# A shared SBUF region for the attention values and the expert weights, with expert 0's weights prefetched during the last part of phase B

A Trainium2 kernel in raw Bass for eight cores, reviewed for correctness before it was run.

## The reference

~~~python
import numpy as np
import jax
import jax.numpy as jnp
def _softmax(x, axis=-1):
    return jax.nn.softmax(x, axis=axis)
def _gelu(x):
    return jax.nn.gelu(x, approximate=True)
def _silu(x):
    return jax.nn.silu(x)
def _sigmoid(x):
    return jax.nn.sigmoid(x)
def _layernorm(x, axis=-1, eps=1e-5):
    m = jnp.mean(x, axis=axis, keepdims=True)
    v = jnp.var(x, axis=axis, keepdims=True)
    return (x - m) / jnp.sqrt(v + eps)
def _scatter_add(tgt, idx, src, axis=0):
    return tgt.at[idx].add(src)
def _segment_sum(src, seg, n):
    return jax.ops.segment_sum(src, seg, n)
kernel_name = 'mk_seq_postln_d1_jaxref_1024_42eae8'
def setup_inputs(seed: int = 0):
    np.random.seed(seed)
    _w = jnp.asarray
    def _L0_attn_setup():
        import jax, jax.numpy as jnp
        import numpy as np
        _PAIRS = [(0, 1), (0, 2), (0, 3), (1, 2), (1, 3), (2, 3)]
        _J6 = jnp.array([[0, 0, 0, 0, 0, 1], [0, 0, 0, 0, -1, 0], [0, 0, 0, 1, 0, 0], [0, 0, 1, 0, 0, 0], [0, -1, 0, 0, 0, 0], [1, 0, 0, 0, 0, 0]], dtype=jnp.float32)
        def exterior(p1, p2):
            parts = [p1[..., i] * p2[..., j] - p1[..., j] * p2[..., i] for i, j in _PAIRS]
            L = jnp.stack(parts, axis=-1)
            n = jnp.maximum(jnp.linalg.norm(L, axis=-1, keepdims=True), 1e-12)
            return L / n
        key = jax.random.key(seed)
        B, T, D, H = (4, 2048, 1024, 16)
        ks = jax.random.split(key, 10)
        s = 0.02
        return {'x': jax.random.normal(ks[0], (B, T, D), dtype=jnp.float32), 'W1_q': jax.random.normal(ks[1], (2 * D, 4 * H), dtype=jnp.float32) * s, 'W2_q': jax.random.normal(ks[2], (2 * D, 4 * H), dtype=jnp.float32) * s, 'W1_k': jax.random.normal(ks[3], (D, 4 * H), dtype=jnp.float32) * s, 'W2_k': jax.random.normal(ks[4], (D, 4 * H), dtype=jnp.float32) * s, 'W_v': jax.random.normal(ks[5], (D, D), dtype=jnp.float32) * s, 'b_v': jnp.zeros((D,), dtype=jnp.float32), 'W_o': jax.random.normal(ks[6], (D, D), dtype=jnp.float32) * s, 'b_o': jnp.zeros((D,), dtype=jnp.float32)}
    _L0_attn_in = _L0_attn_setup()
    def _L0_ffn_setup():
        import jax, jax.numpy as jnp
        import numpy as np
        TOP_K = 2
        EPS = 1e-20
        def _moe(x, w_router, w_gate, w_up, w_down):
            B, S, D = x.shape
            E = w_router.shape[1]
            xf = x.reshape(-1, D)
            T = xf.shape[0]
            scores = jax.nn.softmax(xf @ w_router, axis=-1)
            topk_w, topk_idx = jax.lax.top_k(scores, TOP_K)
            topk_w = topk_w / (jnp.sum(topk_w, axis=-1, keepdims=True) + EPS)
            comb = jnp.zeros((T, E), dtype=xf.dtype).at[jnp.arange(T)[:, None], topk_idx].set(topk_w)
            g = jnp.einsum('td,edh->eth', xf, w_gate)
            u = jnp.einsum('td,edh->eth', xf, w_up)
            h = jax.nn.silu(g) * u
            out_e = jnp.einsum('eth,ehd->etd', h, w_down)
            y = jnp.einsum('etd,te->td', out_e, comb)
            return y.reshape(B, S, D)
        key = jax.random.key(seed)
        ks = jax.random.split(key, 5)
        B, S, D, E, H = (2, 2048, 1024, 8, 1408)
        sd = 1.0 / np.sqrt(D)
        sh = 1.0 / np.sqrt(H)
        return {'x': jax.random.normal(ks[0], (B, S, D), dtype=jnp.float32), 'w_router': jax.random.normal(ks[1], (D, E), dtype=jnp.float32) * sd, 'w_gate': jax.random.normal(ks[2], (E, D, H), dtype=jnp.float32) * sd, 'w_up': jax.random.normal(ks[3], (E, D, H), dtype=jnp.float32) * sd, 'w_down': jax.random.normal(ks[4], (E, H, D), dtype=jnp.float32) * sh}
    _L0_ffn_in = _L0_ffn_setup()
    _d = {
        "L0_attn_x": _L0_attn_in["x"],
        "L0_attn_W1_q": _L0_attn_in["W1_q"],
        "L0_attn_W2_q": _L0_attn_in["W2_q"],
        "L0_attn_W1_k": _L0_attn_in["W1_k"],
        "L0_attn_W2_k": _L0_attn_in["W2_k"],
        "L0_attn_W_v": _L0_attn_in["W_v"],
        "L0_attn_b_v": _L0_attn_in["b_v"],
        "L0_attn_W_o": _L0_attn_in["W_o"],
        "L0_attn_b_o": _L0_attn_in["b_o"],
        "L0_ffn_w_router": _L0_ffn_in["w_router"],
        "L0_ffn_w_gate": _L0_ffn_in["w_gate"],
        "L0_ffn_w_up": _L0_ffn_in["w_up"],
        "L0_ffn_w_down": _L0_ffn_in["w_down"],
    }
    _x0 = _d["L0_attn_x"]
    _d["L0_attn_x"] = jax.random.normal(jax.random.fold_in(jax.random.key(seed), 1), (4, 4096, 1024), dtype=_x0.dtype)
    del _x0
    return _d
def reference(L0_attn_x, L0_attn_W1_q, L0_attn_W2_q, L0_attn_W1_k, L0_attn_W2_k, L0_attn_W_v, L0_attn_b_v, L0_attn_W_o, L0_attn_b_o, L0_ffn_w_router, L0_ffn_w_gate, L0_ffn_w_up, L0_ffn_w_down):
    def _L0_attn_ref(x, W1_q, W2_q, W1_k, W2_k, W_v, b_v, W_o, b_o):
        import jax, jax.numpy as jnp
        import numpy as np
        _PAIRS = [(0, 1), (0, 2), (0, 3), (1, 2), (1, 3), (2, 3)]
        _J6 = jnp.array([[0, 0, 0, 0, 0, 1], [0, 0, 0, 0, -1, 0], [0, 0, 0, 1, 0, 0], [0, 0, 1, 0, 0, 0], [0, -1, 0, 0, 0, 0], [1, 0, 0, 0, 0, 0]], dtype=jnp.float32)
        def exterior(p1, p2):
            parts = [p1[..., i] * p2[..., j] - p1[..., j] * p2[..., i] for i, j in _PAIRS]
            L = jnp.stack(parts, axis=-1)
            n = jnp.maximum(jnp.linalg.norm(L, axis=-1, keepdims=True), 1e-12)
            return L / n
        B, T, D = x.shape
        H = W1_k.shape[1] // 4
        d_head = D // H
        scale = 6.0 ** (-0.5)
        x_prev = jnp.concatenate([jnp.zeros((B, 1, D), dtype=x.dtype), x[:, :-1]], axis=1)
        x_bigram = jnp.concatenate([x, x_prev], axis=-1)
        q1 = (x_bigram @ W1_q).reshape(B, T, H, 4)
        q2 = (x_bigram @ W2_q).reshape(B, T, H, 4)
        L_q = exterior(q1, q2)
        k1 = (x @ W1_k).reshape(B, T, H, 4)
        k2 = (x @ W2_k).reshape(B, T, H, 4)
        L_k = exterior(k1, k2)
        JL_k = L_k @ _J6.T
        attn = jnp.einsum('bqhc,bkhc->bhqk', L_q, JL_k) * scale
        causal = jnp.tril(jnp.ones((T, T), dtype=bool))
        attn = jnp.where(causal, attn, -jnp.inf)
        attn = jax.nn.softmax(attn, axis=-1)
        v = (x @ W_v + b_v).reshape(B, T, H, d_head)
        out = jnp.einsum('bhqk,bkhd->bqhd', attn, v).reshape(B, T, D)
        return out @ W_o + b_o
    def _L0_ffn_ref(x, w_router, w_gate, w_up, w_down):
        import jax, jax.numpy as jnp
        import numpy as np
        TOP_K = 2
        EPS = 1e-20
        def _moe(x, w_router, w_gate, w_up, w_down):
            B, S, D = x.shape
            E = w_router.shape[1]
            xf = x.reshape(-1, D)
            T = xf.shape[0]
            scores = jax.nn.softmax(xf @ w_router, axis=-1)
            topk_w, topk_idx = jax.lax.top_k(scores, TOP_K)
            topk_w = topk_w / (jnp.sum(topk_w, axis=-1, keepdims=True) + EPS)
            comb = jnp.zeros((T, E), dtype=xf.dtype).at[jnp.arange(T)[:, None], topk_idx].set(topk_w)
            g = jnp.einsum('td,edh->eth', xf, w_gate)
            u = jnp.einsum('td,edh->eth', xf, w_up)
            h = jax.nn.silu(g) * u
            out_e = jnp.einsum('eth,ehd->etd', h, w_down)
            y = jnp.einsum('etd,te->td', out_e, comb)
            return y.reshape(B, S, D)
        return _moe(x, w_router, w_gate, w_up, w_down)
    x = L0_attn_x
    x = _layernorm(x + _L0_attn_ref(x, L0_attn_W1_q, L0_attn_W2_q, L0_attn_W1_k, L0_attn_W2_k, L0_attn_W_v, L0_attn_b_v, L0_attn_W_o, L0_attn_b_o), axis=-1)
    x = _layernorm(x + _L0_ffn_ref(x, L0_ffn_w_router, L0_ffn_w_gate, L0_ffn_w_up, L0_ffn_w_down), axis=-1)
    return x
~~~

## The kernel before

This version passed the check below.

Parts that the change does not touch are left out, as marked.

~~~python
from contextlib import ExitStack
import numpy as np
import ml_dtypes
import concourse.bass as bass
import concourse.mybir as mybir
from concourse.bass_utils import run_bass_kernel_spmd
F32 = mybir.dt.float32
I32 = mybir.dt.int32
U16 = mybir.dt.uint16
U32 = mybir.dt.uint32
BF16 = mybir.dt.bfloat16
AF = mybir.ActivationFunctionType
ALU = mybir.AluOpType
AX = mybir.AxisListType
B, T, D, H, DH, C6 = 4, 4096, 1024, 16, 64, 6
NKT = 32
NSLOT = 16
NG = 4
HFF = 1408
NE = 8
NHC = 11
CAP = 576
HALF = CAP // 2
SLOT_TILES = [(0, 128), (128, 128), (256, 128), (384, 128), (512, 64)]
SLOT_ROWS = NE * CAP
ROW = D + 8
NOWHERE = 8192.0
SCALE = float(6.0 ** -0.5)
JSIGN = [1.0, -1.0, 1.0, 1.0, -1.0, 1.0]
TILES_A = [0, 3, 4, 7, 8, 11, 12, 15, 16, 19, 20, 23, 24, 27, 28, 31]
TILES_B = [1, 2, 5, 6, 9, 10, 13, 14, 17, 18, 21, 22, 25, 26, 29, 30]
def kmax(g):
    return 8 * g + 8
def build_program():
    nc = bass.Bass("TRN2", target_bir_lowering=False)
    xt_h = nc.dram_tensor("x_t", [128, NSLOT, 8, 257], F32, kind="ExternalInput").ap()
    xq_h = nc.dram_tensor("xq", [NSLOT * 128, D], F32, kind="ExternalInput").ap()
    masks_h = nc.dram_tensor("masks", [128, NSLOT, 2, 128], BF16, kind="ExternalInput").ap()
    ident_h = nc.dram_tensor("ident_hbm", [128, 128], F32, kind="ExternalInput").ap()
    wkq_h = nc.dram_tensor("w_kq", [128, 8, 384], F32, kind="ExternalInput").ap()
    wv_h = nc.dram_tensor("W_v", [128, 8, D], F32, kind="ExternalInput").ap()
    bvt_h = nc.dram_tensor("b_v_t", [128, 8, 128], F32, kind="ExternalInput").ap()
    signs_h = nc.dram_tensor("signs", [128, H // 2], F32, kind="ExternalInput").ap()
    wo_h = nc.dram_tensor("W_o", [D, D], F32, kind="ExternalInput").ap()
    bob_h = nc.dram_tensor("b_o_b", [128, D], F32, kind="ExternalInput").ap()
    wr_h = nc.dram_tensor("w_router", [D, NE], F32, kind="ExternalInput").ap()
    wgu_h = nc.dram_tensor("w_gate_up", [NE, 128, NHC, 2, 8, 128], F32, kind="ExternalInput").ap()
    wd_h = nc.dram_tensor("w_down", [NE, 128, NHC, D], F32, kind="ExternalInput").ap()
    tri_h = nc.dram_tensor("tri", [128, 256], BF16, kind="ExternalInput").ap()
    slot0_h = nc.dram_tensor("slot0", [128, NE], F32, kind="ExternalInput").ap()
    xs_h = nc.dram_tensor("x_slots", [SLOT_ROWS, ROW], U16, kind="Internal").ap()
    xr_h = nc.dram_tensor("x_rows", [NSLOT * 128, D], BF16, kind="Internal").ap()
    own_h = nc.dram_tensor("own_slot", [128, 5 * NE], F32, kind="ExternalInput").ap()
    tok_h = nc.dram_tensor("own_token", [128, NSLOT], F32, kind="ExternalInput").ap()
    out_h = nc.dram_tensor("out_q", [NSLOT * 128, D], F32, kind="ExternalOutput").ap()
    with ExitStack() as st0:
        sb = lambda *a: st0.enter_context(nc.sbuf_tensor(*a))
        sem = lambda n: st0.enter_context(nc.semaphore(n))
        ident = sb("ident", [128, 128], BF16)
        comb_t = sb("comb", [128, NSLOT, NE], F32)
        rtr_f = sb("rtr_f", [128, 8, NE], F32)
        rtr = sb("rtr", [128, 8, 2 * NE], BF16)
        epsb = sb("epsb", [128, 1], F32)
        tri = sb("tri_sb", [128, 256], BF16)
        slot0 = sb("slot0_sb", [128, NE], F32)
        signs = sb("signs_sb", [128, H // 2], F32)
        slots = sb("slots", [128, NSLOT, 2], U32)
        own_slot = sb("own_sb", [128, 5 * NE], F32)
        tok = sb("tok_sb", [128, NSLOT], F32)
        most = sb("most", [128, 1], I32)
        with ExitStack() as st1:
            sb1 = lambda *a: st1.enter_context(nc.sbuf_tensor(*a))
            Vb = sb1("Vb", [128, NKT, H // 2, 3 * DH], BF16)
            masks = sb1("masks_sb", [128, NSLOT, 2, 128], BF16)
            wo_sb = sb1("wo_sb", [128, 8, D], BF16)
            bob = sb1("bob", [128, D], F32)
            attnT = [sb1("attnT%d" % i, [128, 8, 512], BF16) for i in range(2)]
            bvt = attnT[1][:, 0:2, :].rearrange("p a (b c) -> p (a b) c", c=128)
            JLKT = sb1("JLKT", [128, NKT * 128], BF16)
            LQT = sb1("LQT", [128, NSLOT * 128], BF16)
            with ExitStack() as stA:
                phase_a(nc, stA, sem, xt_h, ident_h, wkq_h, wv_h, wr_h, tri_h, slot0_h, own_h, tok_h, signs_h, masks_h, wo_h, bob_h, bvt_h,
                        xs_h, ident, rtr_f, rtr, epsb, tri, slot0, own_slot, tok, signs, masks, wo_sb, bob, bvt, Vb, JLKT, LQT)
            with ExitStack() as stB:
                phase_b(nc, stB, sem, xq_h, masks, wo_sb, bob, bvt, attnT, signs, ident, xr_h, comb_t,
                        rtr, epsb, tri, slot0, tok, slots, most, xs_h, Vb, JLKT, LQT)
        fullest = nc.values_load(most[0:1, 0:1])
        with nc.If(fullest <= CAP):
            with ExitStack() as stS:
                routed_experts(nc, stS, sem, wgu_h, wd_h, out_h, xs_h, xr_h, ident, own_slot, epsb)
        with nc.Else():
            with ExitStack() as stD:
                dense_experts(nc, stD, sem, wgu_h, wd_h, out_h, xr_h, ident, comb_t, epsb)
    return nc
def phase_a(nc, st, sem, xt_h, ident_h, wkq_h, wv_h, wr_h, tri_h, slot0_h, own_h, tok_h, signs_h, masks_h, wo_h, bob_h, bvt_h,
            xs_h, ident, rtr_f, rtr, epsb, tri, slot0, own_slot, tok, signs, masks, wo_sb, bob, bvt, Vb, JLKT, LQT):
    sb = lambda *a: st.enter_context(nc.sbuf_tensor(*a))
    ps = lambda *a: st.enter_context(nc.psum_tensor(*a))
    wv = sb("wv", [128, 8, D], BF16)
    wkq = sb("wkq", [128, 8, 384], BF16)
    xt = [sb("xt%d" % i, [128, 8, 257], BF16) for i in range(3)]
    kq = sb("kq", [128, 3 * H, 2, 4], F32)
# ... lines 103 to 130 left out
    def v_room(kt):
        return Vb[:, kt].rearrange("p q (i d) -> p q i d", i=3)[:, :, 0:3:2, :]
    with nc.Block() as blk:
        @blk.gpsimd
        def _(g):
# ... lines 136 to 143 left out
            load_x(2)
            g.dma_start(out=ident[:], in_=ident_h).then_inc(ready, 16)
            g.dma_start(out=rtr_f[:], in_=wr_h.rearrange("(dc p) n -> p dc n", p=128)).then_inc(ready, 16)
            g.dma_start(out=tri[:], in_=tri_h).then_inc(ready, 16)
            g.dma_start(out=slot0[:], in_=slot0_h).then_inc(ready, 16)
            g.dma_start(out=signs[:], in_=signs_h).then_inc(ready, 16)
            g.dma_start(out=own_slot[:], in_=own_h).then_inc(ready, 16)
            g.dma_start(out=tok[:], in_=tok_h).then_inc(ready, 16)
            for j in range(3, NSLOT):
                load_x(j)
# ... lines 154 to 160 left out
        @blk.sync
        def _(sy):
            sy.wait_ge(zeros, 1)
            for n in range(SLOT_ROWS // 128):
                sy.dma_start(out=xs_h[n * 128:(n + 1) * 128, :], in_=zrow[:].bitcast(U16)).then_inc(cleared, 16)
            sy.wait_ge(cleared, 16 * (SLOT_ROWS // 128))
        @blk.tensor
        def _(te):
# ... lines 169 to 209 left out
        def _(v):
# ... lines 211 to 251 left out
            v.memset(lsc[1][:], 0.0)
            v.memset(Vb[:, :, :, DH:2 * DH], 1.0)
            v.drain()
            for j in range(NSLOT):
# ... lines 256 to 260 left out
            v.wait_ge(ready, 16 * 7)
            v.tensor_copy(rtr[:, :, 0:NE], rtr_f[:])
            v.drain()
            v.tensor_tensor(rtr[:, :, NE:2 * NE], rtr_f[:], rtr[:, :, 0:NE], ALU.subtract)
            v.drain()
        @blk.scalar
        def _(s):
# ... lines 268 to 273 left out
            def take_own(j):
                s.wait_ge(own, j + 1)
                s.copy(v_room(2 * j), pV[0][:].rearrange("p (q i d) -> p q i d", i=2, d=DH))
                s.drain().then_inc(v_own, 1)
            def norm(j):
# ... lines 279 to 285 left out
            def take_heads(j):
                s.wait_ge(turned, j + 1)
                s.copy(JLKT[:, 2 * j * 128:(2 * j + 1) * 128], pL[:, 0, :])
                s.copy(JLKT[:, (2 * j + 1) * 128:(2 * j + 2) * 128], pL[:, 2, :])
                s.copy(LQT[:, j * 128:(j + 1) * 128], pL[:, 1, :])
                s.drain().then_inc(heads_done, 1)
            for j in range(NSLOT):
                take_own(j)
                take_kq(j)
                norm(j)
                if j >= 2:
                    take_heads(j - 2)
            take_heads(NSLOT - 2)
            take_heads(NSLOT - 1)
RING = 6
def phase_b(nc, st, sem, xq_h, masks, wo_sb, bob, bvt, attnT, signs, ident, xr_h, comb_t,
            rtr, epsb, tri, slot0, tok, slots, most, xs_h, Vb, JLKT, LQT):
    sb = lambda *a: st.enter_context(nc.sbuf_tensor(*a))
    ps = lambda *a: st.enter_context(nc.psum_tensor(*a))
    LQZ = sb("LQZ", [128, 2, 512], BF16)
    PT = [sb("PT%d" % i, [128, 2, 512], BF16) for i in range(RING)]
    avs = sb("avs", [128, 2, 512], F32)
    inv = sb("inv", [128, 512], F32)
    res = [sb("res%d" % i, [128, D], F32) for i in range(2)]
    acc_t = sb("acc", [128, 4, ROW], BF16)
    tags = acc_t[:, :, D:ROW].bitcast(F32)
    xlo_t = sb("xlo", [128, D], BF16)
    xfT_t = sb("xfT_t", [128, 8, 128], BF16)
# ... lines 314 to 341 left out
    av = sem("av")
    av_out = sem("avo")
    sums = sem("sms")
    inverted = sem("inv")
# ... lines 346 to 377 left out
    STEPS = step(NG, 0, 0)
    LAST = 8 * NG - 1
# ... lines 380 to 382 left out
        return sum(1 for i in range(P + 1) if by_scalar(i))
    def turn(p, kc, g):
        return p // 2, p % 2 * kmax(g) + kc - (7 if p < 2 else 0)
    with nc.Block() as blk:
        @blk.gpsimd
        def _(gq):
            gq.wait_ge(bias_set, 1)
            for g in range(NG):
                for qt in range(4 * g, 4 * g + 4):
                    gq.wait_ge(xq_in[qt % 2], 16 * (qt // 2 + 1))
                    gq.tensor_tensor(res[qt % 2][:], res[qt % 2][:], bob[:], ALU.add)
                    gq.drain().then_inc(resid, 1)
                gq.wait_ge(placed, g + 1)
                for qt in range(4 * g, 4 * g + 4):
                    for j in range(2):
                        gq.indirect_dma_start(
                            out=xs_h, out_offset=bass.IndirectOffsetOnAxis(ap=slots[:, qt, j:j + 1], axis=0),
                            in_=acc_t[:, qt % 4, :].bitcast(U16), in_offset=None,
                            bounds_check=SLOT_ROWS - 1, oob_is_err=False).then_inc(moved, 16)
            gq.wait_ge(moved, 16 * 2 * NSLOT)
        @blk.sync
        def _(sy):
            def keep(qt):
                sy.wait_ge(xf, qt + 1)
                sy.dma_start(out=xr_h[qt * 128:(qt + 1) * 128, :], in_=acc_t[:, qt % 4, 0:D]).then_inc(kept, 16)
            for qt in range(NSLOT):
                if qt >= 2:
                    sy.wait_ge(xf, qt - 1)
                sy.dma_start(out=res[qt % 2][:], in_=xq_h[qt * 128:(qt + 1) * 128, :]).then_inc(xq_in[qt % 2], 16)
                if qt >= 2:
                    keep(qt - 2)
            keep(NSLOT - 2)
            keep(NSLOT - 1)
            sy.wait_ge(kept, 16 * NSLOT)
        @blk.tensor
        def _(te):
            def scores(g, p, kc):
# ... lines 420 to 425 left out
                for i in range(2):
                    half = slice(64 * i, 64 * i + 64)
                    ins = te.matmul(pS[n % 2][:, i, off:512], JLKT[half, kc * 128:(kc + 1) * 128],
                                    LQZ[half, p % 2, off:512], start=True, stop=True, tile_position=(64 * i, 0))
                ins.then_inc(score, 1)
            def attend(g, p, kc):
                n = step(g, p, kc)
                off = first(g, kc)
                if kc >= 8 * g:
                    te.wait_ge(masked, diag(g, p, kc) + 1)
                else:
                    te.wait_ge(expd, n + 1)
                if kc == 0 and n:
                    te.wait_ge(av_out, 8 * g + p)
                for i in range(2):
                    ins = te.matmul(pAV[:, i, off:512], Vb[:, kc, p, 64 * i:64 * i + 128], PT[n % RING][:, i, off:512],
                                    start=(kc == 0), stop=(kc == kmax(g) - 1))
                ins.then_inc(av, 1)
# ... lines 444 to 450 left out
            def project(g, qq, c0, c1):
                room = rooms(g)[qq]
                if c0 == 0:
                    te.wait_ge(attn_done, 8 * (g + 1))
                    if g == NG - 1:
                        te.wait_ge(av_out, 8 * NG)
                    if g < NG - 1 and qq == 0 and g:
                        te.wait_ge(placed, g)
# ... lines 459 to 529 left out
            te.wait_ge(placed, NG)
            te.matmul(pX[:, 32:40], tri[:, 128:256], chosen_sum[:], start=True, stop=True).then_inc(counted, 1)
        @blk.scalar
        def _(s):
# ... lines 534 to 557 left out
            for g in range(NG):
                for p in range(8):
                    P = 8 * g + p
# ... lines 561 to 573 left out
        def _(v):
# ... lines 575 to 588 left out
            def take_av(P):
                v.wait_ge(av, step(P // 8, P % 8, kmax(P // 8) - 1) + 1)
                v.tensor_copy(avs[:, 0, :], pAV[:, 0, :])
                v.tensor_copy(avs[:, 1, :], pAV[:, 1, :])
                v.drain().then_inc(av_out, 1)
            def gather_sums(P):
                v.tensor_copy(inv[0:64, :], avs[64:128, 0, :])
# ... lines 596 to 622 left out
            def normalize(g, qq):
                subtract(g, qq)
                split(g, qq)
            def subtract(g, qq):
                qt = 4 * g + qq
                y1_t = res[qt % 2]
# ... lines 629 to 727 left out
            for g in range(NG):
                for p in range(8):
                    P = 8 * g + p
                    for kc in range(kmax(g)):
# ... lines 732 to 737 left out
                        if kc == 2 and P < LAST:
                            spread_q(P + 1)
                        if P and kc == (6 if by_scalar(P - 1) else 4):
                            scale_heads(P - 1)
                        if P == 0 and kc == 5:
# ... lines 743 to 745 left out
                        if g:
# ... lines 747 to 751 left out
                            if o == 13:
                                subtract(g - 1, qq)
                            if o == 14:
                                split(g - 1, qq)
# ... lines 756 to 776 left out
                take_logits(NG - 1, qq)
            softmax_in(NG - 1)
            choose(NG - 1)
            place(NG - 1)
            v.wait_ge(counted, NG + 1)
            v.reduce_max(one4[:, 0:1], pX[:, 32:40], axis=AX.X)
            v.drain()
            v.tensor_copy(most[:], one4[:, 0:1])
            v.drain()
def dense_experts(nc, st, sem, wgu_h, wd_h, out_h, xr_h, ident, comb_t, epsb):
    sb = lambda *a: st.enter_context(nc.sbuf_tensor(*a))
    ps = lambda *a: st.enter_context(nc.psum_tensor(*a))
    acc_t = sb("dacc", [128, NSLOT, D], BF16)
    xfT = sb("xfT", [128, 8, NSLOT * 128], BF16)
    ht_sb = sb("ht", [128, NHC, NSLOT * 128], BF16)
    wg_sb = sb("wg_sb", [128, NHC * 8, 128], BF16)
    wu_sb = sb("wu_sb", [128, NHC * 8, 128], BF16)
    wd_sb = sb("wd_sb", [128, NHC, 1024], BF16)
    sG = [sb("sG%d" % i, [128, 512], BF16) for i in range(2)]
    xc2 = sb("xc2", [128, D], F32)
    sq2 = sb("sq2", [128, D], F32)
    st2 = sb("st2", [128, 2], F32)
    rstd2 = sb("rstd2", [128, 1], F32)
    rln2 = sb("rln2", [128, 1], F32)
    outst = [sb("outst%d" % i, [128, D], F32) for i in range(2)]
    pG = [ps("pG%d" % i, [128, 512], F32) for i in range(2)]
    pU = [ps("pU%d" % i, [128, 512], F32) for i in range(2)]
    pD = ps("pD", [128, 1024], F32)
    pT3 = ps("pT3", [128, 8, 128], BF16)
    acc_in = sem("dac")
    xf_t = sem("tpd")
    xfT_done = sem("xftd")
    wg_in = sem("wg")
    wu_in = sem("wu")
    wd_in = sem("wd")
    gate = sem("gmm")
    up = sem("umm")
    silu = sem("sg")
    hidden = sem("hm")
    down = sem("dmm")
    added = sem("acc")
    var = sem("ln2")
    rstd = sem("sd2")
    out_set = sem("eo")
    out_st = sem("out")
    PER = 4 * NHC
    with nc.Block() as blk:
        @blk.gpsimd
        def _(g):
            for e in range(NE):
                for hc in range(NHC):
                    if e:
                        g.wait_ge(gate, PER * (e - 1) + 4 * (hc + 1))
                    g.dma_start(out=wg_sb[:, hc * 8:(hc + 1) * 8, :],
                                in_=wgu_h[e, :, hc, 0]).then_inc(wg_in, 16)
                    if e:
                        g.wait_ge(up, PER * (e - 1) + 4 * (hc + 1))
                    g.dma_start(out=wu_sb[:, hc * 8:(hc + 1) * 8, :],
                                in_=wgu_h[e, :, hc, 1]).then_inc(wu_in, 16)
                if e:
                    g.wait_ge(down, NSLOT * e)
                g.dma_start(out=wd_sb[:], in_=wd_h[e]).then_inc(wd_in, 16)
        @blk.tensor
        def _(te):
            te.wait_ge(acc_in, 16)
            for t in range(NSLOT):
                if t:
                    te.wait_ge(xfT_done, t)
                for dc in range(8):
                    ins = te.transpose(pT3[:, dc, :], acc_t[:, t, dc * 128:(dc + 1) * 128], ident[:])
                ins.then_inc(xf_t, 1)
            te.wait_ge(xfT_done, NSLOT)
            for e in range(NE):
                te.wait_ge(wg_in, 16 * NHC * (e + 1))
                for i in range(PER):
                    n = PER * e + i
                    hc, tc, b = i // 4, i % 4, n % 2
                    if n >= 2:
                        te.wait_ge(silu, n - 1)
                    for dc in range(8):
                        ins = te.matmul(pG[b][:], wg_sb[:, hc * 8 + dc, :], xfT[:, dc, tc * 512:(tc + 1) * 512],
                                        start=(dc == 0), stop=(dc == 7))
                    ins.then_inc(gate, 1)
                    te.wait_ge(wu_in, 16 * NHC * (e + 1))
                    if n >= 2:
                        te.wait_ge(hidden, n - 1)
                    for dc in range(8):
                        ins = te.matmul(pU[b][:], wu_sb[:, hc * 8 + dc, :], xfT[:, dc, tc * 512:(tc + 1) * 512],
                                        start=(dc == 0), stop=(dc == 7))
                    ins.then_inc(up, 1)
                te.wait_ge(wd_in, 16 * (e + 1))
                te.wait_ge(hidden, PER * (e + 1))
                for t in range(NSLOT):
                    if NSLOT * e + t:
                        te.wait_ge(added, NSLOT * e + t)
                    for hc in range(NHC):
                        for nb in range(2):
                            ins = te.matmul(pD[:, nb * 512:(nb + 1) * 512], ht_sb[:, hc, t * 128:(t + 1) * 128],
                                            wd_sb[:, hc, nb * 512:(nb + 1) * 512], start=(hc == 0), stop=(hc == NHC - 1))
                    ins.then_inc(down, 1)
        @blk.scalar
        def _(s):
            for e in range(NE):
                for i in range(PER):
                    n = PER * e + i
                    s.wait_ge(gate, n + 1)
                    if n >= 2:
                        s.wait_ge(hidden, n - 1)
                    s.activation(sG[n % 2][:], pG[n % 2][:], AF.Silu)
                    s.drain().then_inc(silu, 1)
            for t in range(NSLOT):
                s.wait_ge(var, t + 1)
                s.activation(rln2[:], st2[:, 1:2], AF.Ln, bias=epsb[:, 0:1], scale=1.0 / D)
                s.drain()
                s.activation(rstd2[:], rln2[:], AF.Exp, bias=0.0, scale=-0.5)
                s.drain().then_inc(rstd, 1)
        @blk.vector
        def _(v):
            for t in range(NSLOT):
                v.wait_ge(xf_t, t + 1)
                v.tensor_copy(xfT[:, :, t * 128:(t + 1) * 128], pT3[:])
                v.drain().then_inc(xfT_done, 1)
            for e in range(NE):
                for i in range(PER):
                    n = PER * e + i
                    hc, tc = i // 4, i % 4
                    v.wait_ge(silu, n + 1)
                    v.wait_ge(up, n + 1)
                    v.tensor_tensor(ht_sb[:, hc, tc * 512:(tc + 1) * 512], sG[n % 2][:], pU[n % 2][:], ALU.mult)
                    v.drain().then_inc(hidden, 1)
                for t in range(NSLOT):
                    v.wait_ge(down, NSLOT * e + t + 1)
                    if e < NE - 1:
                        v.scalar_tensor_tensor(acc_t[:, t, :], pD[:], comb_t[:, t, e:e + 1], acc_t[:, t, :],
                                               ALU.mult, ALU.add)
                        v.drain().then_inc(added, 1)
                        continue
                    v.scalar_tensor_tensor(acc_t[:, t, :], pD[:], comb_t[:, t, e:e + 1], acc_t[:, t, :],
                                           ALU.mult, ALU.add, accum_out=st2[:, 0:1])
                    v.drain().then_inc(added, 1)
                    v.tensor_scalar(st2[:, 0:1], st2[:, 0:1], 1.0 / D, None, ALU.mult)
                    v.drain()
                    v.tensor_scalar(xc2[:], acc_t[:, t, :], st2[:, 0:1], None, ALU.subtract)
                    v.drain()
                    v.scalar_tensor_tensor(sq2[:], xc2[:], 1.0, xc2[:], ALU.mult, ALU.mult, accum_out=st2[:, 1:2])
                    v.drain().then_inc(var, 1)
                    v.wait_ge(rstd, t + 1)
                    if t:
                        v.wait_ge(out_st, 16 * t)
                    v.tensor_scalar(outst[t % 2][:], xc2[:], rstd2[:, 0:1], None, ALU.mult)
                    v.drain().then_inc(out_set, 1)
        @blk.sync
        def _(sy):
            sy.dma_start(out=acc_t[:], in_=xr_h.rearrange("(t p) d -> p t d", p=128)).then_inc(acc_in, 16)
            for t in range(NSLOT):
                sy.wait_ge(out_set, t + 1)
                sy.dma_start(out=out_h[t * 128:(t + 1) * 128, :], in_=outst[t % 2][:]).then_inc(out_st, 16)
            sy.wait_ge(out_st, 16 * NSLOT)
def routed_experts(nc, st, sem, wgu_h, wd_h, out_h, xs_h, xr_h, ident, own_slot, epsb):
    sb = lambda *a: st.enter_context(nc.sbuf_tensor(*a))
    ps = lambda *a: st.enter_context(nc.psum_tensor(*a))
    wgu = sb("wgu", [128, NHC, 2, 8, 128], BF16)
    wd = [sb("rwd%d" % i, [128, NHC, D], BF16) for i in range(2)]
    xs = [sb("xs%d" % i, [128, 5, ROW], BF16) for i in range(3)]
    xsT = [sb("xsT%d" % i, [128, 8, CAP], BF16) for i in range(2)]
    ht = sb("rht", [128, NHC, CAP], BF16)
    sg = [sb("rsg%d" % i, [128, HALF], BF16) for i in range(2)]
    is_first = sb("is_first", [128, 5], F32)
    is_second = sb("is_second", [128, 5], F32)
    w_first = sb("w_first", [128, 5], F32)
    w_second = sb("w_second", [128, 5], F32)
    weight = [sb("weight%d" % i, [128, 5], F32) for i in range(2)]
# ... lines 949 to 952 left out
    zsq = sb("zsq", [128, D], BF16)
    zst = sb("zst", [128, 2, 2], F32)
    zln = sb("zln", [128, 1], F32)
    zrstd = sb("zrstd", [128, 2], F32)
    outst = [sb("routst%d" % i, [128, D], F32) for i in range(2)]
    pG = [ps("rpG%d" % i, [128, 512], F32) for i in range(2)]
    pU = [ps("rpU%d" % i, [128, 512], F32) for i in range(2)]
    pD = [ps("rpD%d" % i, [128, D], F32) for i in range(2)]
    pDT = [p[:, 0:512].bitcast(BF16).rearrange("p (a b) -> p a b", a=8) for p in pD]
    gu_in = [sem("gu%d" % i) for i in range(NHC)]
    wd_in = [sem("rwd%d" % i) for i in range(2)]
    xs_in = [sem("xs%d" % i) for i in range(3)]
    turned = sem("trn")
    xsT_done = sem("xstd")
    gate = sem("rg")
    up = sem("ru")
    silu = sem("rsl")
    hidden = sem("rh")
    down = sem("rdn")
    indexed = sem("idx")
    part_in = sem("pti")
    summed = sem("zsm")
# ... lines 975 to 977 left out
    out_set = sem("ros")
    out_st = [sem("rot%d" % i) for i in range(2)]
    PER = 2 * NHC
    def room(e, t):
        return (10 * e + 10 + t if e < NE - 1 else 10 * e + 5 + t) % 2
    def rows_stores(i, n):
        return (n - i + 2) // 3
    def out_stores(i, n):
        return (n - i + 1) // 2 - (5 - i + 1) // 2
    with nc.Block() as blk:
        @blk.gpsimd
        def _(g):
            def load_gate_up(e, hc):
                g.dma_start(out=wgu[:, hc], in_=wgu_h[e, :, hc]).then_inc(gu_in[hc], 16)
            def load_down(e):
                g.dma_start(out=wd[e % 2][:], in_=wd_h[e]).then_inc(wd_in[e % 2], 16)
            def fetch_sums(e):
                g.wait_ge(indexed, e + 1)
                g.wait_ge(turned, 5 * (e + 1))
                for i in range(3):
                    g.wait_ge(rows_st[i], 16 * rows_stores(i, 5 * e))
                for t, (r0, nr) in enumerate(SLOT_TILES):
                    g.indirect_dma_start(
                        out=xs[e % 3][0:nr, t, 0:D], out_offset=None, in_=xr_h,
                        in_offset=bass.IndirectOffsetOnAxis(ap=to_out[e % 2][0:nr, t:t + 1], axis=0),
                        bounds_check=bound, oob_is_err=False).then_inc(part_in, 16)
            def store_sums(e, t):
                k, nr = 5 * e + t, SLOT_TILES[t][1]
                g.wait_ge(rounded, k + 1)
                g.indirect_dma_start(
                    out=xr_h, out_offset=bass.IndirectOffsetOnAxis(ap=to_rows[e % 2][0:nr, t:t + 1], axis=0),
                    in_=zb[k % 3][0:nr, :], in_offset=None,
                    bounds_check=bound, oob_is_err=False).then_inc(rows_st[k % 3], 16)
            def store_out(e, t):
                k, nr = 5 * e + t, SLOT_TILES[t][1]
                g.wait_ge(out_set, k - 4)
                g.indirect_dma_start(
                    out=out_h, out_offset=bass.IndirectOffsetOnAxis(ap=to_out[e % 2][0:nr, t:t + 1], axis=0),
                    in_=outst[k % 2][0:nr, :], in_offset=None,
                    bounds_check=bound, oob_is_err=False).then_inc(out_st[k % 2], 16)
            bound = g.to_reg(SLOT_ROWS - 1)
            for hc in range(NHC):
                load_gate_up(0, hc)
            load_down(0)
            load_down(1)
            g.wait_ge(indexed, 1)
            for e in range(NE):
                for hc in range(NHC):
                    if e + 1 < NE:
                        g.wait_ge(up, PER * e + 2 * (hc + 1))
                        load_gate_up(e + 1, hc)
                    if e and hc == 1:
                        fetch_sums(e)
                for t in range(5):
                    if e < NE - 1:
# ... lines 1033 to 1035 left out
                if e + 2 < NE:
                    g.wait_ge(down, 5 * (e + 1))
                    load_down(e + 2)
            for i in range(2):
                g.wait_ge(out_st[i], 16 * out_stores(i, 5 * NE))
        @blk.sync
        def _(sy):
            def load_slots(e):
                if e >= 3:
                    sy.wait_ge(summed, 5 * (e - 2))
                    sy.wait_ge(indexed, e - 2)
                sy.dma_start(out=xs[e % 3][:, 0:4, :].bitcast(U16),
                             in_=xs_h[e * CAP:e * CAP + 512, :].rearrange("(t p) d -> p t d", p=128)).then_inc(xs_in[e % 3], 16)
                sy.dma_start(out=xs[e % 3][0:64, 4, :].bitcast(U16), in_=xs_h[e * CAP + 512:(e + 1) * CAP, :]).then_inc(xs_in[e % 3], 16)
            for e in range(NE):
                load_slots(e)
            for i in range(3):
                sy.wait_ge(xs_in[i], 32 * ((NE - i + 2) // 3))
        @blk.tensor
        def _(te):
            def turn(e, t):
                r0, nr = SLOT_TILES[t]
                u = t if e == 0 else 10 * e - 5 + t
                te.wait_ge(xs_in[e % 3], 32 * (e // 3 + 1))
                if t >= 2:
# ... lines 1061 to 1065 left out
                for dc in range(8):
                    ins = te.transpose(pDT[u % 2][:, dc, 0:nr], xs[e % 3][0:nr, t, dc * 128:(dc + 1) * 128], ident[0:nr, 0:nr])
                ins.then_inc(turned, 1)
            for t in range(5):
                turn(0, t)
            for e in range(NE):
                te.wait_ge(xsT_done, 5 * (e + 1))
                for hc in range(NHC):
                    te.wait_ge(gu_in[hc], 16 * (e + 1))
                    for hf in range(2):
                        n = PER * e + 2 * hc + hf
                        c0 = hf * HALF
                        if n >= 2:
                            te.wait_ge(silu, n - 1)
                        for dc in range(8):
                            ins = te.matmul(pG[n % 2][:, 0:HALF], wgu[:, hc, 0, dc, :], xsT[e % 2][:, dc, c0:c0 + HALF],
                                            start=(dc == 0), stop=(dc == 7))
                        ins.then_inc(gate, 1)
                        if n >= 2:
                            te.wait_ge(hidden, n - 1)
                        for dc in range(8):
                            ins = te.matmul(pU[n % 2][:, 0:HALF], wgu[:, hc, 1, dc, :], xsT[e % 2][:, dc, c0:c0 + HALF],
                                            start=(dc == 0), stop=(dc == 7))
                        ins.then_inc(up, 1)
                    if hc >= 2 and hc % 2 == 0 and e + 1 < NE:
                        turn(e + 1, hc // 2 - 1)
                te.wait_ge(wd_in[e % 2], 16 * (e // 2 + 1))
                te.wait_ge(hidden, PER * (e + 1))
                for t, (r0, nr) in enumerate(SLOT_TILES):
                    k = 5 * e + t
# ... lines 1096 to 1101 left out
                    for hc in range(NHC):
                        for nb in range(2):
                            ins = te.matmul(pD[room(e, t)][0:nr, nb * 512:(nb + 1) * 512], ht[:, hc, r0:r0 + nr],
                                            wd[e % 2][:, hc, nb * 512:(nb + 1) * 512], start=(hc == 0), stop=(hc == NHC - 1))
                    ins.then_inc(down, 1)
        @blk.scalar
        def _(s):
# ... lines 1109 to 1133 left out
            for e in range(NE):
                for hc in range(NHC):
                    for hf in range(2):
                        n = PER * e + 2 * hc + hf
                        s.wait_ge(gate, n + 1)
                        if n >= 2:
                            s.wait_ge(hidden, n - 1)
# ... lines 1141 to 1147 left out
        def _(v):
            def index(e):
# ... lines 1150 to 1154 left out
                if e >= 3:
                    for i in range(2):
                        v.wait_ge(out_st[i], 16 * out_stores(i, 5 * (e - 1)))
                v.tensor_tensor(is_first[:], tags[:, :, 1], own_slot[:, 5 * e:5 * e + 5], ALU.is_equal)
                v.drain()
# ... lines 1160 to 1166 left out
                v.tensor_add(weight[e % 2][:], w_first[:], w_second[:])
                v.drain().then_inc(indexed, 1)
            def add_up(e, t):
                k, nr = 5 * e + t, SLOT_TILES[t][1]
                b = k % 2
                v.wait_ge(down, k + 1)
                if e and t == 0:
                    v.wait_ge(part_in, 16 * 5 * e)
# ... lines 1175 to 1183 left out
            def normalize(e, t):
# ... lines 1185 to 1187 left out
                if k >= 7:
                    v.wait_ge(out_st[b], 16 * out_stores(b, k))
                v.tensor_scalar(outst[b][0:nr, :], z[b][0:nr, :], zst[0:nr, b, 0:1], zrstd[0:nr, b:b + 1], ALU.add, ALU.mult)
                v.drain().then_inc(out_set, 1)
# ... lines 1192 to 1194 left out
            for e in range(NE):
                index(e)
                for hc in range(NHC):
                    for hf in range(2):
                        n = PER * e + 2 * hc + hf
                        v.wait_ge(silu, n + 1)
                        v.wait_ge(up, n + 1)
                        v.tensor_tensor(ht[:, hc, hf * HALF:(hf + 1) * HALF], sg[n % 2][:], pU[n % 2][:, 0:HALF], ALU.mult)
                        v.drain().then_inc(hidden, 1)
# ... lines 1204 to 1286 left out
~~~

## The change

The first expert's gate, up and down weights used to be loaded only once the expert phase had begun, so the tensor engine waited for them. One long-lived tensor, `big`, now holds `Vb` during attention and the expert weights afterwards. Once the last attention product has been read out, gpsimd starts expert 0's loads into the dead `Vb` bytes while projection, routing and placement still run. The routed and dense paths both take over those weights through the shared `gu_in` and `wd_in` semaphores, and the dense path places its transposed input and late scratch in the same region.

~~~diff
--- before.py
+++ after.py
@@ -22,8 +22,11 @@
 CAP = 576
 HALF = CAP // 2
 SLOT_TILES = [(0, 128), (128, 128), (256, 128), (384, 128), (512, 64)]
 SLOT_ROWS = NE * CAP
+GU = NHC * 2 * 8 * 128
+WD = NHC * D
+BIG = GU + WD + 8 * NSLOT * 128
 ROW = D + 8
 NOWHERE = 8192.0
 SCALE = float(6.0 ** -0.5)
 JSIGN = [1.0, -1.0, 1.0, 1.0, -1.0, 1.0]
@@ -67,11 +70,16 @@
         slots = sb("slots", [128, NSLOT, 2], U32)
         own_slot = sb("own_sb", [128, 5 * NE], F32)
         tok = sb("tok_sb", [128, NSLOT], F32)
         most = sb("most", [128, 1], I32)
+        big = sb("big", [128, BIG], BF16)
+        wgu = big[:, 0:GU].rearrange("p (c g d n) -> p c g d n", c=NHC, g=2, d=8)
+        wd0 = big[:, GU:GU + WD].rearrange("p (c n) -> p c n", c=NHC)
+        gu_in = [sem("gu%d" % i) for i in range(NHC)]
+        wd_in = [sem("rwd%d" % i) for i in range(2)]
         with ExitStack() as st1:
             sb1 = lambda *a: st1.enter_context(nc.sbuf_tensor(*a))
-            Vb = sb1("Vb", [128, NKT, H // 2, 3 * DH], BF16)
+            Vb = big[:, 0:NKT * H // 2 * 3 * DH].rearrange("p (k h n) -> p k h n", k=NKT, h=H // 2)
             masks = sb1("masks_sb", [128, NSLOT, 2, 128], BF16)
             wo_sb = sb1("wo_sb", [128, 8, D], BF16)
             bob = sb1("bob", [128, D], F32)
             attnT = [sb1("attnT%d" % i, [128, 8, 512], BF16) for i in range(2)]
@@ -82,16 +90,16 @@
                 phase_a(nc, stA, sem, xt_h, ident_h, wkq_h, wv_h, wr_h, tri_h, slot0_h, own_h, tok_h, signs_h, masks_h, wo_h, bob_h, bvt_h,
                         xs_h, ident, rtr_f, rtr, epsb, tri, slot0, own_slot, tok, signs, masks, wo_sb, bob, bvt, Vb, JLKT, LQT)
             with ExitStack() as stB:
                 phase_b(nc, stB, sem, xq_h, masks, wo_sb, bob, bvt, attnT, signs, ident, xr_h, comb_t,
-                        rtr, epsb, tri, slot0, tok, slots, most, xs_h, Vb, JLKT, LQT)
+                        rtr, epsb, tri, slot0, tok, slots, most, xs_h, Vb, JLKT, LQT, wgu_h, wd_h, wgu, wd0, gu_in, wd_in)
         fullest = nc.values_load(most[0:1, 0:1])
         with nc.If(fullest <= CAP):
             with ExitStack() as stS:
-                routed_experts(nc, stS, sem, wgu_h, wd_h, out_h, xs_h, xr_h, ident, own_slot, epsb)
+                routed_experts(nc, stS, sem, wgu_h, wd_h, out_h, xs_h, xr_h, ident, own_slot, epsb, big, wgu, wd0, gu_in, wd_in)
         with nc.Else():
             with ExitStack() as stD:
-                dense_experts(nc, stD, sem, wgu_h, wd_h, out_h, xr_h, ident, comb_t, epsb)
+                dense_experts(nc, stD, sem, wgu_h, wd_h, out_h, xr_h, ident, comb_t, epsb, big, wgu, wd0, gu_in, wd_in)
     return nc
 def phase_a(nc, st, sem, xt_h, ident_h, wkq_h, wv_h, wr_h, tri_h, slot0_h, own_h, tok_h, signs_h, masks_h, wo_h, bob_h, bvt_h,
             xs_h, ident, rtr_f, rtr, epsb, tri, slot0, own_slot, tok, signs, masks, wo_sb, bob, bvt, Vb, JLKT, LQT):
     sb = lambda *a: st.enter_context(nc.sbuf_tensor(*a))
@@ -298,9 +306,9 @@
             take_heads(NSLOT - 2)
             take_heads(NSLOT - 1)
 RING = 6
 def phase_b(nc, st, sem, xq_h, masks, wo_sb, bob, bvt, attnT, signs, ident, xr_h, comb_t,
-            rtr, epsb, tri, slot0, tok, slots, most, xs_h, Vb, JLKT, LQT):
+            rtr, epsb, tri, slot0, tok, slots, most, xs_h, Vb, JLKT, LQT, wgu_h, wd_h, wgu, wd0, gu_in, wd_in):
     sb = lambda *a: st.enter_context(nc.sbuf_tensor(*a))
     ps = lambda *a: st.enter_context(nc.psum_tensor(*a))
     LQZ = sb("LQZ", [128, 2, 512], BF16)
     PT = [sb("PT%d" % i, [128, 2, 512], BF16) for i in range(RING)]
@@ -388,8 +396,13 @@
         def _(gq):
             gq.wait_ge(bias_set, 1)
             for g in range(NG):
                 for qt in range(4 * g, 4 * g + 4):
+                    if qt == NSLOT - 2:
+                        gq.wait_ge(av_out, 8 * NG)
+                        for hc in range(NHC):
+                            gq.dma_start(out=wgu[:, hc], in_=wgu_h[0, :, hc]).then_inc(gu_in[hc], 16)
+                        gq.dma_start(out=wd0, in_=wd_h[0]).then_inc(wd_in[0], 16)
                     gq.wait_ge(xq_in[qt % 2], 16 * (qt // 2 + 1))
                     gq.tensor_tensor(res[qt % 2][:], res[qt % 2][:], bob[:], ALU.add)
                     gq.drain().then_inc(resid, 1)
                 gq.wait_ge(placed, g + 1)
@@ -782,24 +795,21 @@
             v.reduce_max(one4[:, 0:1], pX[:, 32:40], axis=AX.X)
             v.drain()
             v.tensor_copy(most[:], one4[:, 0:1])
             v.drain()
-def dense_experts(nc, st, sem, wgu_h, wd_h, out_h, xr_h, ident, comb_t, epsb):
+def dense_experts(nc, st, sem, wgu_h, wd_h, out_h, xr_h, ident, comb_t, epsb, big, wgu, wd_sb, gu_in, wd0_in):
     sb = lambda *a: st.enter_context(nc.sbuf_tensor(*a))
     ps = lambda *a: st.enter_context(nc.psum_tensor(*a))
     acc_t = sb("dacc", [128, NSLOT, D], BF16)
-    xfT = sb("xfT", [128, 8, NSLOT * 128], BF16)
+    xfT = big[:, GU + WD:GU + WD + 8 * NSLOT * 128].rearrange("p (c n) -> p c n", c=8)
     ht_sb = sb("ht", [128, NHC, NSLOT * 128], BF16)
-    wg_sb = sb("wg_sb", [128, NHC * 8, 128], BF16)
-    wu_sb = sb("wu_sb", [128, NHC * 8, 128], BF16)
-    wd_sb = sb("wd_sb", [128, NHC, 1024], BF16)
     sG = [sb("sG%d" % i, [128, 512], BF16) for i in range(2)]
-    xc2 = sb("xc2", [128, D], F32)
-    sq2 = sb("sq2", [128, D], F32)
+    xc2 = big[:, 0:2 * D].bitcast(F32)
+    sq2 = big[:, 2 * D:4 * D].bitcast(F32)
     st2 = sb("st2", [128, 2], F32)
     rstd2 = sb("rstd2", [128, 1], F32)
     rln2 = sb("rln2", [128, 1], F32)
-    outst = [sb("outst%d" % i, [128, D], F32) for i in range(2)]
+    outst = [big[:, i * 2 * D:(i + 1) * 2 * D].bitcast(F32) for i in (2, 3)]
     pG = [ps("pG%d" % i, [128, 512], F32) for i in range(2)]
     pU = [ps("pU%d" % i, [128, 512], F32) for i in range(2)]
     pD = ps("pD", [128, 1024], F32)
     pT3 = ps("pT3", [128, 8, 128], BF16)
@@ -822,21 +832,18 @@
     PER = 4 * NHC
     with nc.Block() as blk:
         @blk.gpsimd
         def _(g):
-            for e in range(NE):
+            for e in range(1, NE):
                 for hc in range(NHC):
-                    if e:
-                        g.wait_ge(gate, PER * (e - 1) + 4 * (hc + 1))
-                    g.dma_start(out=wg_sb[:, hc * 8:(hc + 1) * 8, :],
+                    g.wait_ge(gate, PER * (e - 1) + 4 * (hc + 1))
+                    g.dma_start(out=wgu[:, hc, 0],
                                 in_=wgu_h[e, :, hc, 0]).then_inc(wg_in, 16)
-                    if e:
-                        g.wait_ge(up, PER * (e - 1) + 4 * (hc + 1))
-                    g.dma_start(out=wu_sb[:, hc * 8:(hc + 1) * 8, :],
+                    g.wait_ge(up, PER * (e - 1) + 4 * (hc + 1))
+                    g.dma_start(out=wgu[:, hc, 1],
                                 in_=wgu_h[e, :, hc, 1]).then_inc(wu_in, 16)
-                if e:
-                    g.wait_ge(down, NSLOT * e)
-                g.dma_start(out=wd_sb[:], in_=wd_h[e]).then_inc(wd_in, 16)
+                g.wait_ge(down, NSLOT * e)
+                g.dma_start(out=wd_sb, in_=wd_h[e]).then_inc(wd_in, 16)
         @blk.tensor
         def _(te):
             te.wait_ge(acc_in, 16)
             for t in range(NSLOT):
@@ -846,26 +853,34 @@
                     ins = te.transpose(pT3[:, dc, :], acc_t[:, t, dc * 128:(dc + 1) * 128], ident[:])
                 ins.then_inc(xf_t, 1)
             te.wait_ge(xfT_done, NSLOT)
             for e in range(NE):
-                te.wait_ge(wg_in, 16 * NHC * (e + 1))
+                if e:
+                    te.wait_ge(wg_in, 16 * NHC * e)
+                else:
+                    for hc in range(NHC):
+                        te.wait_ge(gu_in[hc], 16)
                 for i in range(PER):
                     n = PER * e + i
                     hc, tc, b = i // 4, i % 4, n % 2
                     if n >= 2:
                         te.wait_ge(silu, n - 1)
                     for dc in range(8):
-                        ins = te.matmul(pG[b][:], wg_sb[:, hc * 8 + dc, :], xfT[:, dc, tc * 512:(tc + 1) * 512],
+                        ins = te.matmul(pG[b][:], wgu[:, hc, 0, dc, :], xfT[:, dc, tc * 512:(tc + 1) * 512],
                                         start=(dc == 0), stop=(dc == 7))
                     ins.then_inc(gate, 1)
-                    te.wait_ge(wu_in, 16 * NHC * (e + 1))
+                    if e:
+                        te.wait_ge(wu_in, 16 * NHC * e)
                     if n >= 2:
                         te.wait_ge(hidden, n - 1)
                     for dc in range(8):
-                        ins = te.matmul(pU[b][:], wu_sb[:, hc * 8 + dc, :], xfT[:, dc, tc * 512:(tc + 1) * 512],
+                        ins = te.matmul(pU[b][:], wgu[:, hc, 1, dc, :], xfT[:, dc, tc * 512:(tc + 1) * 512],
                                         start=(dc == 0), stop=(dc == 7))
                     ins.then_inc(up, 1)
-                te.wait_ge(wd_in, 16 * (e + 1))
+                if e:
+                    te.wait_ge(wd_in, 16 * e)
+                else:
+                    te.wait_ge(wd0_in[0], 16)
                 te.wait_ge(hidden, PER * (e + 1))
                 for t in range(NSLOT):
                     if NSLOT * e + t:
                         te.wait_ge(added, NSLOT * e + t)
@@ -915,29 +930,28 @@
                                            ALU.mult, ALU.add, accum_out=st2[:, 0:1])
                     v.drain().then_inc(added, 1)
                     v.tensor_scalar(st2[:, 0:1], st2[:, 0:1], 1.0 / D, None, ALU.mult)
                     v.drain()
-                    v.tensor_scalar(xc2[:], acc_t[:, t, :], st2[:, 0:1], None, ALU.subtract)
+                    v.tensor_scalar(xc2, acc_t[:, t, :], st2[:, 0:1], None, ALU.subtract)
                     v.drain()
-                    v.scalar_tensor_tensor(sq2[:], xc2[:], 1.0, xc2[:], ALU.mult, ALU.mult, accum_out=st2[:, 1:2])
+                    v.scalar_tensor_tensor(sq2, xc2, 1.0, xc2, ALU.mult, ALU.mult, accum_out=st2[:, 1:2])
                     v.drain().then_inc(var, 1)
                     v.wait_ge(rstd, t + 1)
                     if t:
                         v.wait_ge(out_st, 16 * t)
-                    v.tensor_scalar(outst[t % 2][:], xc2[:], rstd2[:, 0:1], None, ALU.mult)
+                    v.tensor_scalar(outst[t % 2], xc2, rstd2[:, 0:1], None, ALU.mult)
                     v.drain().then_inc(out_set, 1)
         @blk.sync
         def _(sy):
             sy.dma_start(out=acc_t[:], in_=xr_h.rearrange("(t p) d -> p t d", p=128)).then_inc(acc_in, 16)
             for t in range(NSLOT):
                 sy.wait_ge(out_set, t + 1)
-                sy.dma_start(out=out_h[t * 128:(t + 1) * 128, :], in_=outst[t % 2][:]).then_inc(out_st, 16)
+                sy.dma_start(out=out_h[t * 128:(t + 1) * 128, :], in_=outst[t % 2]).then_inc(out_st, 16)
             sy.wait_ge(out_st, 16 * NSLOT)
-def routed_experts(nc, st, sem, wgu_h, wd_h, out_h, xs_h, xr_h, ident, own_slot, epsb):
+def routed_experts(nc, st, sem, wgu_h, wd_h, out_h, xs_h, xr_h, ident, own_slot, epsb, big, wgu, wd0, gu_in, wd_in):
     sb = lambda *a: st.enter_context(nc.sbuf_tensor(*a))
     ps = lambda *a: st.enter_context(nc.psum_tensor(*a))
-    wgu = sb("wgu", [128, NHC, 2, 8, 128], BF16)
-    wd = [sb("rwd%d" % i, [128, NHC, D], BF16) for i in range(2)]
+    wd = [wd0, big[:, GU + WD:GU + 2 * WD].rearrange("p (c n) -> p c n", c=NHC)]
     xs = [sb("xs%d" % i, [128, 5, ROW], BF16) for i in range(3)]
     xsT = [sb("xsT%d" % i, [128, 8, CAP], BF16) for i in range(2)]
     ht = sb("rht", [128, NHC, CAP], BF16)
     sg = [sb("rsg%d" % i, [128, HALF], BF16) for i in range(2)]
@@ -958,10 +972,8 @@
     pG = [ps("rpG%d" % i, [128, 512], F32) for i in range(2)]
     pU = [ps("rpU%d" % i, [128, 512], F32) for i in range(2)]
     pD = [ps("rpD%d" % i, [128, D], F32) for i in range(2)]
     pDT = [p[:, 0:512].bitcast(BF16).rearrange("p (a b) -> p a b", a=8) for p in pD]
-    gu_in = [sem("gu%d" % i) for i in range(NHC)]
-    wd_in = [sem("rwd%d" % i) for i in range(2)]
     xs_in = [sem("xs%d" % i) for i in range(3)]
     turned = sem("trn")
     xsT_done = sem("xstd")
     gate = sem("rg")
@@ -989,9 +1001,9 @@
         def _(g):
             def load_gate_up(e, hc):
                 g.dma_start(out=wgu[:, hc], in_=wgu_h[e, :, hc]).then_inc(gu_in[hc], 16)
             def load_down(e):
-                g.dma_start(out=wd[e % 2][:], in_=wd_h[e]).then_inc(wd_in[e % 2], 16)
+                g.dma_start(out=wd[e % 2], in_=wd_h[e]).then_inc(wd_in[e % 2], 16)
             def fetch_sums(e):
                 g.wait_ge(indexed, e + 1)
                 g.wait_ge(turned, 5 * (e + 1))
                 for i in range(3):
@@ -1015,13 +1027,10 @@
                     out=out_h, out_offset=bass.IndirectOffsetOnAxis(ap=to_out[e % 2][0:nr, t:t + 1], axis=0),
                     in_=outst[k % 2][0:nr, :], in_offset=None,
                     bounds_check=bound, oob_is_err=False).then_inc(out_st[k % 2], 16)
             bound = g.to_reg(SLOT_ROWS - 1)
-            for hc in range(NHC):
-                load_gate_up(0, hc)
-            load_down(0)
+            g.wait_ge(indexed, 1)
             load_down(1)
-            g.wait_ge(indexed, 1)
             for e in range(NE):
                 for hc in range(NHC):
                     if e + 1 < NE:
                         g.wait_ge(up, PER * e + 2 * (hc + 1))
~~~

## The check

The check is the build for the chip, then a run in the instruction-level simulator with its race detector on. The run must end, and the outputs must be finite and agree with the reference within bounds. The ways it can end:

A. it passes
B. a data race: two accesses to the same memory (SBUF, PSUM or DRAM) that nothing orders, a PSUM bank conflict among them
C. a semaphore race: a wait that different increments can meet, or an increment or clear that is not ordered with a wait and can change what the wait sees
D. deadlock or hang: instructions wait on each other for ever, whether the build finds the cycle, the simulator stops, or the run times out
E. NaN or inf turns up in an output or on the way
F. wrong values: finite, but they differ from the reference by more than the check allows
G. a read of memory that was never written or still holds another tile's data, or an access out of bounds
H. the build refuses the kernel: no space, an operand or instruction that the hardware rules do not allow, or a check of the builder such as low-precision accumulation
I. the chip stops the program with an error

## The review, before the run

**Layout of `big`.** GU = 11·2·8·128 = 22528, WD = 11264, and BIG = 22528 + 11264 + 16384 = 50176 elements.
- `Vb` needs 32·8·192 = 49152 and fits.
- `wgu` is 0–22528 and `wd0` is 22528–33792.
- The routed `wd[1]` is 33792–45056, and the dense `xfT` is 33792–50176. All are in bounds, and views used together are disjoint.
- `Vb`, the routed weights and the dense `xfT` keep the old strides within a partition, so `v_room`, the ones memset and their matmul slices address as before.

**Prefetch over `Vb`, the main hazard.** The last visible readers are the `attend` matmuls. Each step's second matmul increments `av`. `take_av(P)` waits for the final step of P, copies `pAV`, then does `v.drain().then_inc(av_out, 1)`. That happens once per P, 32 times in all. gpsimd waits `gq.wait_ge(av_out, 8 * NG)`, which is 32, before the first DMA. PE runs in order, so every earlier read of `Vb` is covered. Projection reads `attnT` and `wo_sb`, not `Vb`. A hidden line using `Vb` late would break this, but none is suggested.

**Deadlock from the new wait.** It sits before qt = 14 in group 3.
- Tile 14's `xq` load already needs `xf` ≥ 13, so tile 12 must be normalized. Tile 12 is projected only after `attn_done` reaches 32.
- Inside group 3's loop, vector handles group 2's tiles, which need `resid` only up to 12.
- The adds for tiles 12 and 13 and the scatter after `placed` 3 precede the new wait in gpsimd's order.
- Nothing on the way to `take_av(31)` needs gpsimd beyond it, so there is no cycle.

**Semaphore counts, routed.** The prefetch gives `gu_in[hc]` 16 and `wd_in[0]` 16. The removed `load_gate_up(0, hc)` and `load_down(0)` gave exactly those. TensorE waits `16 * (e + 1)` and `16 * (e // 2 + 1)` as before. The load for e+1 follows `up`, which follows the wait on the earlier value. `load_down(1)` now follows `indexed` 1, which depends on sync and vector rather than on gpsimd.

**DMAs in flight over the block's end.** `big` and the semaphores live in `st0`, so nothing is reallocated under the DMAs. The first reads in either branch follow `gu_in[hc]` ≥ 16 and `wd_in[0]` ≥ 16. All semaphores were already entered on `st0`, so the total is unchanged.

**Dense path.**
- Its loads start at e = 1, and the waits are `16 * NHC * e` and `16 * e`, which match. Expert 0 waits on the prefetch semaphores.
- `xc2`, `sq2` and `outst` take elements 0–8192, inside `wgu`. They are written only at e = 7 after `down`. The `down` matmuls wait `hidden` ≥ PER·8, so every gate and up read is over and no load remains. They do not touch `wd0` or `xfT`.
- The parameter `wd0_in` avoids a clash with the local `wd_in`.

**Space, the place of least trust.** `big` is 100352 bytes per partition against 98304 for `Vb`, so phases A and B each grow by 2048.
- Phase B's visible total is about 2.3 K persistent + 100352 + 57344 + 41024, roughly 201000. The Trainium skill's SBUF page gives about 208 KiB usable (212992). About 12000 bytes remain for the hidden tiles, which look like small statistics and one or two rows.
- Phase A's visible total is about 196400, with about 16600 left.
- Dense falls to about 182.6 K. Routed is near 190 K.

**Operands.** The fp32-to-bf16 casting loads remain on gpsimd with unchanged shapes. Bitcasts of sliced views were already used for `tags`. The arithmetic is unchanged. Rows 64–127 of slot tile 4 are read for tags as before, and the change leaves that code alone.

Chances: A 0.84, B 0.04, C 0.01, D 0.02, E 0.005, F 0.01, G 0.02, H 0.05, I 0.005.

Forecast: A

## The result

The version passed the check. It also gave the right result on a Trainium2 chip.

## Why

The check passed and the chip gave the right result. No earlier failing try and no run with a part left out is shown, so the reasons below come from the code.

**Writing over `Vb`.** The prefetch writes elements 0 to 33792 of `big`, and `Vb` covers 0 to 49152. The visible readers of `Vb` are the `attend` matmuls.

- The second matmul of each step increments `av`.
- `take_av(P)` waits for the last step of P, copies `pAV`, and ends with `v.drain().then_inc(av_out, 1)`.
- gpsimd waits `gq.wait_ge(av_out, 8 * NG)`, which is 32, before its first load.

The value 32 is known to be reached. `project` already held `te.wait_ge(av_out, 8 * NG)` for the last group in the version that passed. A wait for 31 could have let the loads run beside the last pair of heads' reads, which is a race (not run).

**No cycle from the new wait.** In gpsimd's order the wait comes just before the `xq_in` wait for tile 14. The load of tile 14 is issued by sync after `sy.wait_ge(xf, qt - 1)`, which is `xf` at 13. Tile 12 belongs to the last group, and its projection comes after TensorE's own wait for `av_out` 32. So gpsimd's next wait already needed that count, and the new wait asks for nothing that comes later. The lines that raise `xf` are left out, so this step rests partly on their names.

**Semaphore counts in the routed path.** The prefetch adds 16 to each `gu_in[hc]` and to `wd_in[0]`, and the old expert 0 loads are gone.

- Each `gu_in[hc]` ends at 8 · 16 = 128, and the last wait is `16 * (e + 1)` = 128.
- `wd_in[0]` counts experts 0, 2, 4 and 6, which is 64, and the wait at e = 6 is `16 * (e // 2 + 1)` = 64.

Keeping the old loads as well would have put 32 on `gu_in[hc]` early. Expert 1's wait for 32 could then pass before its weights came (not run).

**Loads in flight across the end of phase B.** Phase B's gpsimd stream ends on `moved`, not on `gu_in`. The target and the semaphores are entered on `st0`, so neither is released with phase B. Both branches wait before reading: `te.wait_ge(gu_in[hc], 16 * (e + 1))` in one, `te.wait_ge(gu_in[hc], 16)` in the other. A weight tile allocated inside `stB` would not have had this protection.

**Dense path, by reading.** Loads now start at e = 1, and the waits became `16 * NHC * e` and `16 * e`. At e = 7 the first is 1232, equal to 11 · 7 · 16. A wait left at `e + 1` would have hung at e = 1. It would need 352 where only 176 arrive, because expert 2's loads wait for expert 1's `gate` counts.

The scratch `xc2`, `sq2` and `outst` takes elements 0 to 8192, which are gate and up slices 0 to 3. It is written in the last expert's pass alone, after `down`. The `down` matmuls follow `te.wait_ge(hidden, PER * (e + 1))`, and no later expert's load remains, so those slices are dead by then. Scratch placed in the `wd0` range would have met the next tile's `down` matmuls.

**Space.** `big` is 2048 bytes per partition larger than `Vb` was. The visible total of phase B is about 201000 bytes, and the build accepted the whole.

**Not settled.** `nc.If(fullest <= CAP)` picks a branch from the data, on each core, and which branch ran is not shown. A branch that no core took was built, but its ordering has no run behind it. The left-out lines are also taken on trust, in particular that none reads `Vb` late. How much time the prefetch saves is not shown.

## On a chip

The right result on the chip covers no more than the branch that each core's inputs chose, by the code's `nc.If(fullest <= CAP)`. A simulator pass also leaves the gain open: the Trainium skill's SBUF page says that a DMA issued from gpsimd can stall on descriptor writing while VectorE runs in a 2-port mode, and no timing of this prefetch is shown.

## The review in hindsight

The forecast was right. The step that decided it was the chain "Each step's second matmul increments `av`", then the drained copy in `take_av`, then the wait for 32, which orders the prefetch after the visible reads of `Vb`. The routed and dense counts were matched with the loads, and the pass supports those of a branch that ran.

Two arguments could have been firmer. The review reached 32 by saying the increment "happens once per P", though the calls of `take_av` are not printed. The printed TensorE wait `te.wait_ge(av_out, 8 * NG)` in `project` shows that the count is reached in a version known to pass. The same wait, through tile 14's load, largely closes the deadlock question.

The review also treated both branches alike and did not say that one run may exercise only one of them. Space was a fair place to trust least, since hidden tiles share what remains.

## What to carry to other kernels

When a prefetch is moved into memory that an earlier phase still uses, find the last reader and check that the issuing engine waits for a completion that follows it, with the final count worked out. An existing wait on the same count in a passing version is good evidence that the count is reached. Check as well that nothing leading to that count needs work that the waiting engine does after the new wait. When loads move from one phase to another, recount every semaphore over all trips, and keep the semaphore alive until the consumer's wait and the target until the consumer's last read. Where a runtime branch picks the consumer, check each branch by reading, since a run may show only one.
